# A change to a kernel

A Trainium2 kernel in raw Bass. Each change is traced through the code before it is run; then its result is given, and at the end why.

## The inputs

From the reference program:

~~~python
kernel_name = 'mk_prb_d1_jaxref_r8_2b4651'
_drawn_inputs = setup_inputs
def setup_inputs(seed: int=0):
    np.random.seed(seed)
    _w = jnp.asarray
    def _L0_attn_setup():
        import jax, jax.numpy as jnp
        import numpy as np
        B, N, D, H = (4, 512, 128, 16)
        HD = D // H
        def _kernel(x):
            return jax.nn.elu(x) + 1.0
        key = jax.random.key(seed)
        k1, k2, k3, k4 = jax.random.split(key, 4)
        x = jax.random.normal(k1, (B, N, D), dtype=jnp.float32)
        w_qkv = jax.random.normal(k2, (3 * D, D), dtype=jnp.float32) * (1.0 / np.sqrt(D))
        w_out = jax.random.normal(k3, (D, D), dtype=jnp.float32) * (1.0 / np.sqrt(D))
        b_out = jax.random.normal(k4, (D,), dtype=jnp.float32) * 0.01
        return {'x': x, 'w_qkv': w_qkv, 'w_out': w_out, 'b_out': b_out}
    _L0_attn_in = _L0_attn_setup()
    def _L0_ffn_setup():
        import jax, jax.numpy as jnp
        import numpy as np
        TOP_K = 2
        key = jax.random.key(seed)
        ks = jax.random.split(key, 5)
        B, S, H, I, E = (4, 256, 128, 512, 8)
        scale_hi = (2.0 / (H + I)) ** 0.5
        scale_he = (2.0 / (H + E)) ** 0.5
        return {'x': jax.random.normal(ks[0], (B, S, H), dtype=jnp.float32), 'router_w': jax.random.normal(ks[1], (E, H), dtype=jnp.float32) * scale_he, 'gate_w': jax.random.normal(ks[2], (E, I, H), dtype=jnp.float32) * scale_hi, 'up_w': jax.random.normal(ks[3], (E, I, H), dtype=jnp.float32) * scale_hi, 'down_w': jax.random.normal(ks[4], (E, H, I), dtype=jnp.float32) * scale_hi}
    _L0_ffn_in = _L0_ffn_setup()
    _d = {'L0_attn_x': _L0_attn_in['x'], 'L0_attn_w_qkv': _L0_attn_in['w_qkv'], 'L0_attn_w_out': _L0_attn_in['w_out'], 'L0_attn_b_out': _L0_attn_in['b_out'], 'L0_ffn_router_w': _L0_ffn_in['router_w'], 'L0_ffn_gate_w': _L0_ffn_in['gate_w'], 'L0_ffn_up_w': _L0_ffn_in['up_w'], 'L0_ffn_down_w': _L0_ffn_in['down_w']}
    _x0 = _d['L0_attn_x']
    _d['L0_attn_x'] = jax.random.normal(jax.random.fold_in(jax.random.key(seed), 1), (4, 512, 128), dtype=_x0.dtype)
    del _x0
    return _d
def setup_inputs(seed=0):
    import zlib
    import numpy as np
    out = dict(_drawn_inputs(seed))
    spreads = {}
    factors = {'L0_attn_b_out': 5.642}
    for name, (base, spread) in spreads.items():
        noise = np.random.default_rng([zlib.crc32(name.encode()), seed]).standard_normal(out[name].shape)
        drawn = base * np.exp(spread * noise) if base else spread * noise
        out[name] = jnp.asarray(drawn.astype(out[name].dtype))
    for name, factor in factors.items():
        out[name] = (out[name] * factor).astype(out[name].dtype)
    return out
~~~

## The kernel

This version passes the check below. Parts that the changes do not touch are left out, as marked.

~~~python
from contextlib import ExitStack
import numpy as np
import concourse.bass as bass
from concourse import mybir
F32 = mybir.dt.float32
F16 = mybir.dt.float16
I32 = mybir.dt.int32
U32 = mybir.dt.uint32
ALU = mybir.AluOpType
ACT = mybir.ActivationFunctionType
AX_X = mybir.AxisListType.X
P = 128
D = 128
NBATCH, SEQ = 4, 512
T = NBATCH * SEQ
NT = T // P
TPB = SEQ // P
H, HD = 16, 8
E, I = 8, 512
IC = I // P
TOP = 2
NS = (TOP * T + E * (P - 1)) // P
RING = 3
NR = NS // RING
NWORD = RING + 2
assert NR * RING == NS
LN_EPS, Z_EPS = 1e-5, 1e-6
TAKEN = 1e30
NO_ROW = 2 * TOP * T
_SIZES = dict(ident=P, upper=P, ones=P, prefix=P, total=E, rev=E, tiles=NS, lanes=P, steps=NT,
              below=E * E, code=TOP * NT, heads=D)
COL, _at = {}, 0
for _name, _n in _SIZES.items():
    COL[_name] = (_at, _at + _n)
    _at += _n
NCONST = _at
WARM = 4
def constants():
    c = np.zeros((P, NCONST), np.float32)
    p = np.arange(P)
    def put(name, value):
        c[:, COL[name][0]:COL[name][1]] = value
    put("ident", np.eye(P))
    put("upper", p[:, None] < p[None, :])
    put("ones", 1.0)
    tile, expert = p // E, p % E
    put("prefix", (expert[:, None] == expert) & (tile[:, None] < tile))
    put("total", expert[:, None] == np.arange(E))
    put("rev", E - np.arange(E))
    put("tiles", np.arange(NS))
    put("lanes", p)
    put("steps", P * np.arange(NT))
    put("below", (np.arange(E)[None, :] < np.arange(E)[:, None]).reshape(-1))
    token = P * np.arange(NT)[None, :] + p[:, None] + 1
    put("code", np.concatenate([-token, token], 1))
    put("heads", (p[:, None] // HD) == (p[None, :] // HD))
    return c
def moe_attention_block(nc, x, wqkv, wout, bout, router, gate, up, down, const, out):
    with ExitStack() as ctx:
        def sb(name, shape, dt=F32):
            return ctx.enter_context(nc.sbuf_tensor(name, shape, dt))
        def sem(name):
            return ctx.enter_context(nc.semaphore(name))
        bank = [ctx.enter_context(nc.psum_tensor(f"bank{n}", [P, 512], F32)) for n in range(8)]
        xn_rows = nc.dram_tensor("xn_rows", (T, D), F32, kind="Internal").ap()
        expert_rows = nc.dram_tensor("expert_rows", (TOP * T, D), F32, kind="Internal").ap()
        X = sb("X", [P, NT, D])
        XN = sb("XN", [P, NT, D])
        XNT = sb("XNT", [P, T])
# ... lines 70 to 76 left out
        K = sb("K", [P, NCONST])
# ... lines 78 to 83 left out
        rs = sb("rs", [P, NT])
        ek = sb("ek", [P, 2, SEQ])
        rk = sb("rk", [P, 2, SEQ])
        eq = sb("eq", [P, 2, SEQ])
        rq = sb("rq", [P, 2, SEQ])
        PK = sb("PK", [P, NBATCH, SEQ])
        PQ = sb("PQ", [P, NBATCH, SEQ])
        V1 = sb("V1", [P, NT, D + 1])
        KVD = sb("KVD", [P, NBATCH, 2, D])
        eps = sb("eps", [P, 1])
        den = sb("den", [P, 2, SEQ])
        OT = sb("OT", [P, 2, SEQ])
        XB = sb("XB", [P, NT, D])
        top = sb("top", [P, TOP, NT])
        L2 = sb("L2", [P, NT, E])
        Ls = sb("Ls", [P, NT, E])
        Ex = sb("Ex", [P, NT, E])
# ... lines 101 to 105 left out
        OH = sb("OH", [P, TOP, NT, E])
        M16 = sb("M16", [P, NT * E], F16)
        psum2 = sb("psum2", [P, NT])
        WT = sb("WT", [P, TOP, NT, E])
# ... lines 110 to 125 left out
        tiles16 = sb("tiles16", [P, NS, TOP * NT], F16)
        lanes16 = sb("lanes16", [P, P, TOP * NT], F16)
        code16 = sb("code16", [P, TOP * NT], F16)
        OHcode = sb("OHcode", [P, NS, TOP * NT], F16)
        OHlo = sb("OHlo", [P, P, TOP * NT], F16)
        code = sb("code_of_slot", [P, NS])
# ... lines 132 to 134 left out
        IDX = sb("IDX", [P, NS, 2], U32)
# ... lines 136 to 144 left out
        XG = sb("XG", [P, RING, D])
        XGT = sb("XGT", [P, RING, P])
        SG = sb("SG", [P, I])
        HG = sb("HG", [P, I])
        HT = sb("HT", [P, I])
        Y = sb("Y", [P, RING, D])
        Y01 = sb("Y01", [P, TOP, NT, D])
        def k_(name, n=None):
            a, b = COL[name]
            return K[:, a:b]
        def over_tiles(ap, n=NT):
            return ap.unsqueeze(1).to_broadcast([P, n, E])
        def over_experts(ap, n=NT):
            return ap.unsqueeze(2).to_broadcast([P, n, E])
        x_loaded = [sem(f"x_loaded{q}") for q in range(NBATCH)]
        const_loaded = sem("const_loaded")
# ... lines 161 to 169 left out
        xt_made = sem("xt_made")
        xt_copied = sem("xt_copied")
        consts16 = sem("consts16")
        logits_made = sem("logits_made")
        shifted = sem("shifted")
        exp_ready = sem("exp_ready")
        chosen = sem("chosen")
        tot_made = sem("tot_made")
        tot_copied = sem("tot_copied")
        rank_made = sem("rank_made")
        weights_ready = sem("weights_ready")
        sumw_made = sem("sumw_made")
        tables_ready = sem("tables_ready")
        onehot_ready = sem("onehot_ready")
        code_made = sem("code_made")
        index_ready = sem("index_ready")
        word_ready = sem("word_ready")
        mean_step = sem("mean_step")
        den_made = sem("den_made")
        den_taken = sem("den_taken")
        inverted = sem("inverted")
        eps_ready = sem("eps_ready")
        k_made = sem("k_made")
        v_made = sem("v_made")
        q_made = sem("q_made")
        k_taken = sem("k_taken")
        negative = sem("negative")
        k_terms = sem("k_terms")
        q_terms = sem("q_terms")
        v_taken = sem("v_taken")
        q_taken = sem("q_taken")
        phik_ready = sem("phik_ready")
        phiq_ready = sem("phiq_ready")
        v_ones = sem("v_ones")
        kv_made = sem("kv_made")
        kv_ready = sem("kv_ready")
        num_made = sem("num_made")
        o_ready = sem("o_ready")
        proj_made = sem("proj_made")
        proj_added = sem("proj_added")
        xb_ready = sem("xb_ready")
        gathered = [sem(f"gathered{r}") for r in range(RING)]
        scattered = [sem(f"scattered{r}") for r in range(RING)]
        indices_copied = sem("indices_copied")
        xgt_made = sem("xgt_made")
# ... lines 215 to 227 left out
        out_stored = sem("out_stored")
        x_d = x.rearrange("(q c p) d -> q p c d", p=P, c=TPB)
        xn_d = xn_rows.rearrange("(q c p) d -> q p c d", p=P, c=TPB)
        er_d = expert_rows.rearrange("(k q c p) d -> k q p c d", k=TOP, p=P, c=TPB)
        out_d = out.rearrange("(q c p) d -> q p c d", p=P, c=TPB)
        def quarter(buf, q):
            return buf[:, q * TPB:(q + 1) * TPB, :]
        def turn_bank(q):
            return bank[6 + q % 2]
        def kv_bank(b):
            return bank[5][:, b * (D + 1):(b + 1) * (D + 1)] if b < 3 else bank[2][:, 0:D + 1]
        def num_bank(b):
            return bank[(7, 4)[b % 2]]
        def den_bank(b):
            return bank[(6, 0)[b % 2]]
        def proj_bank(b):
            return bank[(1, 2)[b % 2]]
        block = ctx.enter_context(nc.Block())
        @block.sync
        def _(sp):
            for q in range(0, NBATCH, 2):
                sp.dma_start(quarter(X, q), x_d[q]).then_inc(x_loaded[q], 16)
            sp.dma_start(Wr[:], router).then_inc(attn_weights_loaded, 16)
            sp.dma_start(Wqkv[:], wqkv).then_inc(attn_weights_loaded, 16)
            sp.dma_start(Wout[:], wout).then_inc(attn_weights_loaded, 16)
            sp.dma_start(Bout[:], bout.partition_broadcast(P)).then_inc(attn_weights_loaded, 16)
            sp.dma_start(Wg[:], gate).then_inc(gate_loaded, 16)
            sp.dma_start(Wu[:], up).then_inc(up_loaded, 16)
            sp.dma_start(Wd[:], down).then_inc(down_loaded, 16)
            for r in range(RING):
                sp.wait_ge(scattered[r], 16 * NR)
            for q in range(NBATCH):
                sp.dma_start(quarter(Y01[:, 0], q), er_d[0, q]).then_inc(first_loaded[q], 16)
            for q in range(NBATCH):
                sp.wait_ge(final_ready, q + 1)
                sp.dma_start(out_d[q], quarter(X, q)).then_inc(out_stored, 16)
            sp.wait_ge(out_stored, 16 * NBATCH)
        @block.scalar
        def _(act):
            for q in range(1, NBATCH, 2):
                act.dma_start(quarter(X, q), x_d[q]).then_inc(x_loaded[q], 16)
            act.dma_start(K[:], const).then_inc(const_loaded, 16)
            act.wait_ge(var_ready, 1)
            nc.scalar.activation(std[:], var[:], ACT.Sqrt).then_inc(std_ready, 1)
            for q in range(NBATCH):
                act.wait_ge(xt_made, q + 1)
                nc.scalar.copy(XNT[:, q * SEQ:(q + 1) * SEQ], turn_bank(q)[:]).then_inc(xt_copied, 1)
                act.wait_ge(xn_ready, (q + 1) * TPB)
                act.dma_start(xn_d[q], quarter(XN, q)).then_inc(xn_stored, 16)
            taken = [0]
            def phi_terms(source, ez, rz, done, done_value, b):
                if b >= 2:
                    act.wait_ge(done_value, b - 1)
                nc.scalar.activation(ez[:, b % 2], source, ACT.Relu, scale=-1.0).then_inc(negative, 1)
                taken[0] += 1
                nc.scalar.activation(rz[:, b % 2], source, ACT.Relu).then_inc(done[0], 1)
                act.wait_ge(negative, taken[0])
                nc.scalar.activation(ez[:, b % 2], ez[:, b % 2], ACT.Exp, scale=-1.0).then_inc(done[1], 1)
            for b in range(NBATCH):
                act.wait_ge(k_made, b + 1)
                phi_terms(bank[0][:], ek, rk, (k_taken, k_terms), phik_ready, b)
                act.wait_ge(v_made, b + 1)
                nc.scalar.copy(V1[:, b * TPB:(b + 1) * TPB, 0:D],
                               bank[1][:].rearrange("p (c d) -> p c d", d=D)).then_inc(v_taken, 1)
                act.wait_ge(q_made, b + 1)
                phi_terms(bank[2][:], eq, rq, (q_taken, q_terms), phiq_ready, b)
                if b == 0:
                    act.wait_ge(shifted, 1)
                    nc.scalar.activation(Ex[:], Ls[:], ACT.Exp).then_inc(exp_ready, 1)
            nc.scalar.preload_act_table(ACT.Silu)
            act.wait_ge(eps_ready, 1)
            for b in range(NBATCH):
                act.wait_ge(den_made, b + 1)
                if b >= 2:
                    act.wait_ge(o_ready, b - 1)
                nc.scalar.activation(den[:, b % 2], den_bank(b)[:], ACT.Identity,
                                     bias=eps[:]).then_inc(den_taken, 1)
            def activate(s, first=False):
                act.wait_ge(gate_made, s + 1)
                if not first:
                    act.wait_ge(hidden_ready, s)
                nc.scalar.activation(SG[:], bank[0][:], ACT.Silu).then_inc(silu_ready, 1)
                act.wait_ge(ht_made, s + 1)
                if not first:
                    act.wait_ge(y_made, s)
                nc.scalar.copy(HT[:], bank[2][:]).then_inc(ht_copied, 1)
            activate(0, first=True)
            with act.Fori(1, NS) as s:
                activate(s)
            for q in range(NBATCH):
                if q == 0:
                    for r in range(RING):
                        act.wait_ge(scattered[r], 16 * NR)
                act.dma_start(quarter(Y01[:, 1], q), er_d[1, q]).then_inc(second_loaded[q], 16)
        @block.gpsimd
        def _(pool):
            nc.gpsimd.memset(V1[:, :, D:D + 1], 1.0).then_inc(v_ones, 1)
            nc.gpsimd.memset(eps[:], Z_EPS).then_inc(eps_ready, 1)
            pool.wait_ge(const_loaded, 16)
            nc.gpsimd.tensor_copy(upper16[:], k_("upper"))
            nc.gpsimd.tensor_copy(ones16[:], k_("ones"))
            nc.gpsimd.tensor_copy(prefix16[:], k_("prefix"))
            nc.gpsimd.tensor_copy(total16[:], k_("total")).then_inc(consts16, 1)
            pool.wait_ge(consts16, 1)
            for q in range(NBATCH):
                pool.wait_ge(x_loaded[q], 16)
            pool.wait_ge(attn_weights_loaded, 64)
            nc.gpsimd.tensor_tensor(XB[:], X[:], Bout[:].unsqueeze(1).to_broadcast([P, NT, D]),
                                    ALU.add).then_inc(xb_ready, 1)
            def phi(b):
                for terms, ez, rz, to, done in ((k_terms, ek, rk, PK, phik_ready),
                                                (q_terms, eq, rq, PQ, phiq_ready)):
                    pool.wait_ge(terms, b + 1)
                    nc.gpsimd.tensor_tensor(to[:, b], ez[:, b % 2], rz[:, b % 2], ALU.add).then_inc(done, 1)
            for b in range(NBATCH):
                phi(b)
            pool.wait_ge(index_ready, 1)
            pool.wait_ge(xn_stored, 16 * NBATCH)
            def gather(r, tile):
                nc.gpsimd.tensor_copy(gidx[:, r], IDX[:, tile, 0:1]).then_inc(indices_copied, 1)
                pool.wait_ge(indices_copied, 1)
                nc.gpsimd.indirect_dma_start(
                    XG[:, r], None, xn_rows, bass.IndirectOffsetOnAxis(gidx[:, r], 0)).then_inc(gathered[r], 16)
                pool.sem_clear(indices_copied)
            def scatter(r, tile):
                nc.gpsimd.tensor_copy(sidx[:, r], IDX[:, tile, 1:2]).then_inc(indices_copied, 1)
                pool.wait_ge(indices_copied, 1)
                nc.gpsimd.indirect_dma_start(
                    expert_rows, bass.IndirectOffsetOnAxis(sidx[:, r], 0), Y[:, r], None,
                    bounds_check=TOP * T - 1, oob_is_err=False).then_inc(scattered[r], 16)
                pool.sem_clear(indices_copied)
            for r in range(RING):
                gather(r, slice(r, r + 1))
            with pool.Fori(0, NR - 1) as i:
                for r in range(RING):
                    s = i * RING + r
                    pool.wait_ge(xgt_made, s + 1)
                    gather(r, bass.ds(s + RING, 1))
                    pool.wait_ge(y_ready, s + 1)
                    scatter(r, bass.ds(s, 1))
            for r in range(RING):
                s = NS - RING + r
                pool.wait_ge(y_ready, s + 1)
                scatter(r, slice(s, s + 1))
            for r in range(RING):
                pool.wait_ge(scattered[r], 16 * NR)
        @block.vector
        def _(dve):
            steps = [0]
            def step(ins):
                steps[0] += 1
                ins.then_inc(dve_step, 1)
                dve.wait_ge(dve_step, steps[0])
# ... lines 381 to 388 left out
            step(last)
            v.tensor_scalar(var[:], mv[:, :, 1], LN_EPS, None, ALU.add).then_inc(var_ready, 1)
            dve.wait_ge(std_ready, 1)
            step(v.reciprocal(rstd[:], std[:]))
            step(v.tensor_tensor(newt[:], rstd[:], rstd[:], ALU.mult))
            step(v.tensor_tensor(newt[:], newt[:], var[:], ALU.mult))
            step(v.tensor_scalar(newt[:], newt[:], -0.5, 1.5, ALU.mult, ALU.add))
            step(v.tensor_tensor(rs[:], rstd[:], newt[:], ALU.mult))
            for t in range(NT):
                v.tensor_scalar(XN[:, t], X[:, t], mv[:, t, 0:1], rs[:, t:t + 1],
                                ALU.subtract, ALU.mult).then_inc(xn_ready, 1)
            dve.wait_ge(const_loaded, 16)
            v.tensor_copy(tiles16[:], k_("tiles").unsqueeze(2).to_broadcast([P, NS, TOP * NT]))
            v.tensor_copy(code16[:], k_("code"))
            v.tensor_copy(lanes16[:], k_("lanes").unsqueeze(2).to_broadcast(
                [P, P, TOP * NT])).then_inc(tables_ready, 1)
            dve.wait_ge(logits_made, NBATCH)
            L = bank[3][:, 0:NT * E].rearrange("p (t e) -> p t e", e=E)
            step(v.tensor_reduce(top[:, 0], L, AX_X, ALU.max))
            def choose(k, logits):
                step(v.tensor_tensor(cand[:], logits, over_experts(top[:, k]), ALU.is_ge))
                step(v.tensor_tensor(cand[:], cand[:], over_tiles(k_("rev")), ALU.mult))
                step(v.tensor_reduce(mark[:], cand[:], AX_X, ALU.max))
                step(v.tensor_tensor(OH[:, k], over_tiles(k_("rev")), over_experts(mark[:]), ALU.is_equal))
            choose(0, L)
            step(v.scalar_tensor_tensor(L2[:], OH[:, 0], -TAKEN, L, ALU.mult, ALU.add))
            step(v.tensor_reduce(top[:, 1], L2[:], AX_X, ALU.max))
            choose(1, L2[:])
            v.tensor_tensor(M16[:].rearrange("p (t e) -> p t e", e=E), OH[:, 0], OH[:, 1],
                            ALU.add).then_inc(chosen, 1)
            v.tensor_tensor(Ls[:], L, over_experts(top[:, 0]), ALU.subtract).then_inc(shifted, 1)
            dve.wait_ge(tot_made, 1)
# ... lines 421 to 428 left out
            step(v.reciprocal(psum2[:], psum2[:]))
            v.tensor_tensor(WTs[:], WTs[:], over_experts(psum2[:]), ALU.mult).then_inc(weights_ready, 1)
            dve.wait_ge(rank_made, 1)
            v.tensor_copy(cnt[:], bank[4][:, P:P + E])
            step(v.tensor_tensor(gt[:], bank[4][:, P:P + E].unsqueeze(2).to_broadcast([P, E, NT]),
                                 k_("steps").unsqueeze(1).to_broadcast([P, E, NT]), ALU.is_gt))
            step(v.tensor_reduce(ntile[:], gt[:], AX_X, ALU.add))
            step(v.tensor_tensor(basep[:], ntile[:].unsqueeze(1).to_broadcast([P, E, E]),
                                 k_("below").rearrange("p (a b) -> p a b", b=E), ALU.mult))
            step(v.tensor_reduce(base[:], basep[:], AX_X, ALU.add))
            step(v.scalar_tensor_tensor(slot[:], over_tiles(base[:]), float(P),
                                        bank[4][:, 0:P].rearrange("p (t e) -> p t e", e=E),
                                        ALU.mult, ALU.add))
            step(v.tensor_tensor(WT[:], OH[:], slot[:].unsqueeze(1).to_broadcast([P, TOP, NT, E]), ALU.mult))
            step(v.tensor_reduce(pos[:], WT[:], AX_X, ALU.add))
            step(v.tensor_copy(posi[:], pos[:].rearrange("p k t -> p (k t)")))
            v.tensor_scalar(hilo[:, 0], posi[:], 7, None, ALU.arith_shift_right)
            step(v.tensor_scalar(hilo[:, 1], posi[:], P - 1, None, ALU.bitwise_and))
            step(v.tensor_copy(hilo16[:], hilo[:]))
            dve.wait_ge(tables_ready, 1)
            step(v.tensor_tensor(OHcode[:], tiles16[:], hilo16[:, 0:1].to_broadcast([P, NS, TOP * NT]),
                                 ALU.is_equal))
            v.tensor_tensor(OHcode[:], OHcode[:], code16[:].unsqueeze(1).to_broadcast([P, NS, TOP * NT]),
                            ALU.mult)
            v.tensor_tensor(OHlo[:], lanes16[:], hilo16[:, 1:2].to_broadcast([P, P, TOP * NT]),
                            ALU.is_equal).then_inc(onehot_ready, 1)
            def mean_weight(j):
                if j == 0:
                    dve.wait_ge(sumw_made, 1)
                    v.tensor_reduce(sumw[:], bank[7][:, 0:NT * E].rearrange("p (t e) -> p e t", e=E),
                                    AX_X, ALU.add).then_inc(mean_step, 1)
                    return
                dve.wait_ge(mean_step, j)
                if j == 1:
                    ins = v.tensor_scalar(cnt[:], cnt[:], 1.0, None, ALU.max)
                elif j == 2:
                    ins = v.reciprocal(cnt[:], cnt[:])
                elif j == 3:
                    ins = v.tensor_tensor(meanw[:], sumw[:], cnt[:], ALU.mult)
                elif j == 4:
                    ins = v.tensor_scalar(eid[:, 1:NS + 1], eid[:, 1:NS + 1], -1.0, float(E), ALU.mult, ALU.add)
                elif j == 5:
                    ins = v.tensor_tensor(ge[:], over_tiles(k_("rev"), NS), over_experts(eid[:, 1:NS + 1], NS),
                                          ALU.is_equal)
                elif j == 6:
                    ins = v.tensor_tensor(ge[:], ge[:], over_tiles(meanw[:], NS), ALU.mult)
                else:
                    ins = v.tensor_reduce(scale[:], ge[:], AX_X, ALU.add)
                ins.then_inc(mean_step, 1)
            def kv_blocks(b):
                dve.wait_ge(kv_made, max(b, NBATCH - 2) + 1)
                kv = kv_bank(b)
                v.tensor_tensor(KVD[:, b, 0], kv[:, 0:D], k_("heads"), ALU.mult)
                v.tensor_tensor(KVD[:, b, 1], kv[:, D:D + 1].to_broadcast([P, D]), k_("heads"),
                                ALU.mult).then_inc(kv_ready, 1)
            for b in range(NBATCH):
                kv_blocks(b)
            mean_weight(0)
            dve.wait_ge(code_made, 1)
            step(v.tensor_copy(code[:], bank[3][:, P:P + NS]))
            step(v.scalar_tensor_tensor(row1[:], code[:], -1.0, code[:], ALU.mult, ALU.max))
            v.tensor_scalar(IDX[:, :, 0], row1[:], -1.0, 0.0, ALU.add, ALU.max)
            v.tensor_scalar(second[:], code[:], 0.0, float(T), ALU.is_gt, ALU.mult)
            step(v.tensor_scalar(pad[:], code[:], 0.0, float(NO_ROW), ALU.is_equal, ALU.mult))
            step(v.scalar_tensor_tensor(row1[:], row1[:], -1.0, second[:], ALU.add, ALU.add))
            v.tensor_tensor(IDX[:, :, 1], row1[:], pad[:], ALU.add).then_inc(index_ready, 1)
            step(v.tensor_tensor(ge[:], k_("tiles").unsqueeze(2).to_broadcast([P, NS, E]),
                                 over_tiles(base[:], NS), ALU.is_ge))
            step(v.memset(eid[:], 0.0))
            step(v.tensor_reduce(eid[:, 1:NS + 1], ge[:], AX_X, ALU.add))
            step(v.tensor_scalar(eid[:, 1:NS + 1], eid[:, 1:NS + 1], -1.0, None, ALU.add))
            def nth(m):
                return eid[:, m:m + (NR - 1) * RING + 1:RING]
            step(v.tensor_copy(words[:], nth(NWORD - 1)))
            for m in range(NWORD - 2, -1, -1):
                step(v.scalar_tensor_tensor(words[:], words[:], float(E), nth(m), ALU.mult, ALU.add))
            v.tensor_copy(word[:], words[:]).then_inc(word_ready, 1)
            def divide(b):
                dve.wait_ge(den_taken, b + 1)
                v.reciprocal(den[:, b % 2], den[:, b % 2]).then_inc(inverted, 1)
                mean_weight(2 * b + 1)
                dve.wait_ge(inverted, b + 1)
                dve.wait_ge(num_made, b + 1)
                if b >= 2:
                    dve.wait_ge(proj_made, b - 1)
                v.tensor_tensor(OT[:, b % 2], num_bank(b)[:], den[:, b % 2], ALU.mult).then_inc(o_ready, 1)
                if b + 1 < NBATCH:
                    mean_weight(2 * b + 2)
            def add_projection(b):
                if b == 0:
                    dve.wait_ge(xb_ready, 1)
                dve.wait_ge(proj_made, b + 1)
                v.tensor_tensor(quarter(X, b), quarter(XB, b),
                                proj_bank(b)[:].rearrange("p (c d) -> p c d", d=D),
                                ALU.add).then_inc(proj_added, 1)
            for b in range(NBATCH):
                divide(b)
# ... lines 526 to 528 left out
            def rows_copied(n, s):
                dve.wait_ge(xgt_made, s + 1)
                v.tensor_copy(XGT[:, n], bank[3][:, 0:P]).then_inc(xgt_copied, 1)
            def hidden(s, first=False):
                dve.wait_ge(silu_ready, s + 1)
                dve.wait_ge(up_made, s + 1)
                if not first:
                    dve.wait_ge(ht_made, s)
                v.tensor_tensor(HG[:], SG[:], bank[1][:], ALU.mult).then_inc(hidden_ready, 1)
            def result(r, s, turn, tile):
                dve.wait_ge(y_made, s + 1)
                if turn is not None:
                    dve.wait_ge(scattered[r], turn * 16)
                v.tensor_scalar(Y[:, r], bank[4][:, 0:D], scale[:, tile], None,
                                ALU.mult).then_inc(y_ready, 1)
            def turn(i, first=False, last=False):
                for r in range(RING):
                    s = i * RING + r
                    if not last or r + 2 < RING:
                        rows_copied((r + 2) % RING, s + 2)
                    if not last or r + 1 < RING:
                        hidden(s + 1)
                    result(r, s, None if first else i,
                           slice(s, s + 1) if first or last else bass.ds(s, 1))
# ... lines 553 to 560 left out
            for q in range(NBATCH):
                dve.wait_ge(first_loaded[q], 16)
                v.tensor_tensor(quarter(X, q), quarter(X, q), quarter(Y01[:, 0], q),
                                ALU.add).then_inc(final_step, 1)
                dve.wait_ge(final_step, q + 1)
                dve.wait_ge(second_loaded[q], 16)
                v.tensor_tensor(quarter(X, q), quarter(X, q), quarter(Y01[:, 1], q),
                                ALU.add).then_inc(final_ready, 1)
        @block.tensor
        def _(pe):
            mm, tp = nc.tensor.matmul, nc.tensor.transpose
            ident = k_("ident")
            pe.wait_ge(const_loaded, 16)
            for _ in range(WARM):
                mm(bank[7][:], ident, K[:, 0:512], start=True, stop=True)
            def turn_in(q):
                if q >= 2:
                    pe.wait_ge(xt_copied, q - 1)
                for c in range(TPB):
                    t = q * TPB + c
                    pe.wait_ge(xn_ready, t + 1)
                    last = tp(turn_bank(q)[:, c * P:(c + 1) * P], XN[:, t], ident)
                last.then_inc(xt_made, 1)
            def logits(q):
                pe.wait_ge(attn_weights_loaded, 64)
                pe.wait_ge(xt_copied, q + 1)
                for t in range(q * TPB, (q + 1) * TPB):
                    last = mm(bank[3][:, t * E:(t + 1) * E], XNT[:, t * P:(t + 1) * P], Wr[:],
                              start=True, stop=True)
                last.then_inc(logits_made, 1)
            def project(b, n):
                if n == 0:
                    if b:
                        pe.wait_ge(q_taken, b)
                    mm(bank[2][:], Wqkv[:, 0:D], XNT[:, b * SEQ:(b + 1) * SEQ],
                       start=True, stop=True).then_inc(q_made, 1)
                    return
                taken, made = ((k_taken, k_made), (v_taken, v_made))[n - 1]
                if b:
                    pe.wait_ge(taken, b)
                for c in range(TPB):
                    t = b * TPB + c
                    last = mm(bank[n - 1][:, c * P:(c + 1) * P], XNT[:, t * P:(t + 1) * P],
                              Wqkv[:, n * D:(n + 1) * D], start=True, stop=True)
                last.then_inc(made, 1)
            def kv_sum(b):
                pe.wait_ge(phik_ready, b + 1)
                pe.wait_ge(v_taken, b + 1)
                if b == 0:
                    pe.wait_ge(v_ones, 1)
                if b == NBATCH - 1:
                    pe.wait_ge(q_taken, NBATCH)
                for c in range(TPB):
                    last = mm(kv_bank(b), PK[:, b, c * P:(c + 1) * P], V1[:, b * TPB + c],
                              start=(c == 0), stop=(c == TPB - 1))
                last.then_inc(kv_made, 1)
            turn_in(0)
            turn_in(1)
            logits(0)
            turn_in(2)
            project(0, 1)
            logits(1)
            turn_in(3)
            project(0, 2)
            logits(2)
            project(0, 0)
            logits(3)
            project(1, 1)
            pe.wait_ge(chosen, 1)
            pe.wait_ge(consts16, 1)
            mm(bank[7][:, 256:384], M16[:], ones16[:], start=True, stop=True).then_inc(tot_made, 1)
            mm(bank[4][:, 0:P], upper16[:], M16[:], start=True, stop=False)
            project(1, 2)
            pe.wait_ge(tot_copied, 1)
            mm(bank[4][:, 0:P], tot16[:], prefix16[:], start=False, stop=True)
            mm(bank[4][:, P:P + E], tot16[:], total16[:], start=True, stop=True).then_inc(rank_made, 1)
            project(1, 0)
            kv_sum(0)
# ... lines 639 to 642 left out
            mm(bank[7][:, 0:NT * E], k_("ones"), WTs[:].rearrange("p t e -> p (t e)"),
               start=True, stop=True).then_inc(sumw_made, 1)
            kv_sum(1)
            project(3, 1)
# ... lines 647 to 650 left out
            pe.wait_ge(onehot_ready, 1)
            for c in range(TOP * NT):
                last = mm(bank[3][:, P:P + NS], OHlo[:, :, c], OHcode[:, :, c],
                          start=(c == 0), stop=(c == TOP * NT - 1))
            last.then_inc(code_made, 1)
            def divide(b):
                pe.wait_ge(kv_ready, NBATCH)
                pe.wait_ge(phiq_ready, b + 1)
                if b == 0:
                    pe.wait_ge(mean_step, 1)
                if b >= 2:
                    pe.wait_ge(o_ready, b - 1)
                mm(den_bank(b)[:], KVD[:, b, 1], PQ[:, b], start=True, stop=True).then_inc(den_made, 1)
                mm(num_bank(b)[:], KVD[:, b, 0], PQ[:, b], start=True, stop=True).then_inc(num_made, 1)
            def project_out(b):
                pe.wait_ge(o_ready, b + 1)
                if b >= 2:
                    pe.wait_ge(proj_added, b - 1)
                for c in range(TPB):
                    last = mm(proj_bank(b)[:, c * P:(c + 1) * P], OT[:, b % 2, c * P:(c + 1) * P],
                              Wout[:], start=True, stop=True)
                last.then_inc(proj_made, 1)
            divide(0)
            divide(1)
            for b in range(NBATCH):
                project_out(b)
                if b + 2 < NBATCH:
                    divide(b + 2)
            def rows_turned(r, s, turn, first=False):
                pe.wait_ge(gathered[r], turn * 16 + 16)
                if not first:
                    pe.wait_ge(xgt_copied, s)
                tp(bank[3][:, 0:P], XG[:, r], ident).then_inc(xgt_made, 1)
            def gate_up(made, taken, n, weights, r, s, e, first=False):
                pe.wait_ge(xgt_copied, s + 1)
                if not first:
                    pe.wait_ge(taken, s)
                mm(bank[n][:], XGT[:, r], weights[:, bass.ds(e * I, I)],
                   start=True, stop=True).then_inc(made, 1)
            def hidden_turned(s, first):
                pe.wait_ge(hidden_ready, s + 1)
                if not first:
                    pe.wait_ge(ht_copied, s)
                for c in range(IC):
                    last = tp(bank[2][:, c * P:(c + 1) * P], HG[:, c * P:(c + 1) * P], ident)
                last.then_inc(ht_made, 1)
            def lower(s, e, first=False):
                pe.wait_ge(ht_copied, s + 1)
                if not first:
                    pe.wait_ge(y_ready, s)
                for c in range(IC):
                    last = mm(bank[4][:, 0:D], HT[:, c * P:(c + 1) * P],
                              Wd[:, bass.ds(e * I + c * D, D)], start=(c == 0), stop=(c == IC - 1))
                last.then_inc(y_made, 1)
            def experts_of(n):
                w = pe.value_load(word[0:1, n], min_val=0, max_val=E ** NWORD - 1)
                return [(w // E ** m) % E for m in range(NWORD)]
# ... lines 708 to 739 left out
def kernel(L0_attn_x, L0_attn_w_qkv, L0_attn_w_out, L0_attn_b_out, L0_ffn_router_w, L0_ffn_gate_w,
           L0_ffn_up_w, L0_ffn_down_w):
    import concourse.bacc as bacc
    from concourse.bass_utils import run_bass_kernel_spmd
    def laid(a, shape=None):
        a = np.ascontiguousarray(a)
        return a if shape is None else a.reshape(shape)
# ... lines 747 to 758 left out
    args = [nc.dram_tensor(name, a.shape, F32, kind="ExternalInput").ap() for name, a in arrays.items()]
    out = nc.dram_tensor("out", (T, D), F32, kind="ExternalOutput").ap()
# ... lines 761 to 764 left out
~~~

## The check

Each version is built for the chip and then run in the instruction-level simulator with its race detector on. The run must end, and the outputs must be finite and agree with the reference within bounds. A version can fail by a data race, a semaphore race, a deadlock, NaN or inf, wrong values, a read of memory that it has not written, or a refusal by the build. The simulator fills memory that was never written with NaN and refuses most reads of bytes that still belong to an earlier tile. The race detector takes semaphore waits and drains, with what follows from them, as order. Queue order serves between TensorE's matmuls and transposes, except in the row-tile case below; on another engine it does not order a compute instruction's write after an earlier compute instruction's read, whatever the distance. It also counts as data races, when nothing orders them, two engines on one PSUM bank and 32-partition quadrant, reads included; two matmuls from different row tiles of one tiling mode into one bank and quadrant; and two Pool instructions in which different Q7 cores both read or both write the same 16 partitions, the cores being counted from each operand's start partition. A wait on an engine's compute instruction covers its earlier compute instructions. Most reads of SBUF or PSUM bytes last written under another tensor's name are refused, padding included.

## Change 1, to the kernel above

~~~diff
--- before.py
+++ after.py
@@ -28,7 +28,7 @@
 TAKEN = 1e30
 NO_ROW = 2 * TOP * T
 _SIZES = dict(ident=P, upper=P, ones=P, prefix=P, total=E, rev=E, tiles=NS, lanes=P, steps=NT,
-              below=E * E, code=TOP * NT, heads=D)
+              below=E * E, code=TOP * NT, heads=D, headsel=H)
 COL, _at = {}, 0
 for _name, _n in _SIZES.items():
     COL[_name] = (_at, _at + _n)
@@ -54,6 +54,7 @@
     token = P * np.arange(NT)[None, :] + p[:, None] + 1
     put("code", np.concatenate([-token, token], 1))
     put("heads", (p[:, None] // HD) == (p[None, :] // HD))
+    put("headsel", (p[:, None] // HD) == np.arange(H))
     return c
 def moe_attention_block(nc, x, wqkv, wout, bout, router, gate, up, down, const, out):
     with ExitStack() as ctx:
@@ -89,9 +90,11 @@
         PK = sb("PK", [P, NBATCH, SEQ])
         PQ = sb("PQ", [P, NBATCH, SEQ])
         V1 = sb("V1", [P, NT, D + 1])
-        KVD = sb("KVD", [P, NBATCH, 2, D])
-        eps = sb("eps", [P, 1])
-        den = sb("den", [P, 2, SEQ])
+        KVD = sb("KVD", [P, NBATCH, D])
+        KSD = sb("KSD", [P, NBATCH, H])
+        den = sb("den", [P, 2, TPB, H])
+        z = sb("z", [P, 2, TPB, H])
+        O = sb("O", [P, 2, TPB, D])
         OT = sb("OT", [P, 2, SEQ])
         XB = sb("XB", [P, NT, D])
         top = sb("top", [P, TOP, NT])
@@ -179,16 +182,16 @@
         rank_made = sem("rank_made")
         weights_ready = sem("weights_ready")
         sumw_made = sem("sumw_made")
-        tables_ready = sem("tables_ready")
+        lanes_ready = sem("lanes_ready")
+        tiles_ready = sem("tiles_ready")
         onehot_ready = sem("onehot_ready")
         code_made = sem("code_made")
         index_ready = sem("index_ready")
         word_ready = sem("word_ready")
         mean_step = sem("mean_step")
         den_made = sem("den_made")
-        den_taken = sem("den_taken")
+        den_ready = sem("den_ready")
         inverted = sem("inverted")
-        eps_ready = sem("eps_ready")
         k_made = sem("k_made")
         v_made = sem("v_made")
         q_made = sem("q_made")
@@ -205,6 +208,8 @@
         kv_ready = sem("kv_ready")
         num_made = sem("num_made")
         o_ready = sem("o_ready")
+        ot_made = sem("ot_made")
+        ot_copied = sem("ot_copied")
         proj_made = sem("proj_made")
         proj_added = sem("proj_added")
         xb_ready = sem("xb_ready")
@@ -233,15 +238,17 @@
         def quarter(buf, q):
             return buf[:, q * TPB:(q + 1) * TPB, :]
         def turn_bank(q):
-            return bank[6 + q % 2]
+            return bank[4 + q]
         def kv_bank(b):
-            return bank[5][:, b * (D + 1):(b + 1) * (D + 1)] if b < 3 else bank[2][:, 0:D + 1]
+            return bank[(5, 0)[b // 2]][:, b % 2 * (D + 1):(b % 2 + 1) * (D + 1)]
         def num_bank(b):
             return bank[(7, 4)[b % 2]]
         def den_bank(b):
-            return bank[(6, 0)[b % 2]]
+            return bank[(6, 2)[b % 2]]
+        def ot_bank(b):
+            return bank[(5, 3)[b % 2]]
         def proj_bank(b):
-            return bank[(1, 2)[b % 2]]
+            return bank[b % 2]
         block = ctx.enter_context(nc.Block())
         @block.sync
         def _(sp):
@@ -269,11 +276,17 @@
             act.dma_start(K[:], const).then_inc(const_loaded, 16)
             act.wait_ge(var_ready, 1)
             nc.scalar.activation(std[:], var[:], ACT.Sqrt).then_inc(std_ready, 1)
+            act.wait_ge(const_loaded, 16)
+            nc.scalar.copy(lanes16[:], k_("lanes").unsqueeze(2).to_broadcast(
+                [P, P, TOP * NT])).then_inc(lanes_ready, 1)
             for q in range(NBATCH):
                 act.wait_ge(xt_made, q + 1)
                 nc.scalar.copy(XNT[:, q * SEQ:(q + 1) * SEQ], turn_bank(q)[:]).then_inc(xt_copied, 1)
                 act.wait_ge(xn_ready, (q + 1) * TPB)
                 act.dma_start(xn_d[q], quarter(XN, q)).then_inc(xn_stored, 16)
+            nc.scalar.copy(code16[:], k_("code"))
+            nc.scalar.copy(tiles16[:], k_("tiles").unsqueeze(2).to_broadcast(
+                [P, NS, TOP * NT])).then_inc(tiles_ready, 1)
             taken = [0]
             def phi_terms(source, ez, rz, done, done_value, b):
                 if b >= 2:
@@ -295,13 +308,11 @@
                     act.wait_ge(shifted, 1)
                     nc.scalar.activation(Ex[:], Ls[:], ACT.Exp).then_inc(exp_ready, 1)
             nc.scalar.preload_act_table(ACT.Silu)
-            act.wait_ge(eps_ready, 1)
             for b in range(NBATCH):
-                act.wait_ge(den_made, b + 1)
+                act.wait_ge(ot_made, b + 1)
                 if b >= 2:
-                    act.wait_ge(o_ready, b - 1)
-                nc.scalar.activation(den[:, b % 2], den_bank(b)[:], ACT.Identity,
-                                     bias=eps[:]).then_inc(den_taken, 1)
+                    act.wait_ge(proj_made, b - 1)
+                nc.scalar.copy(OT[:, b % 2], ot_bank(b)[:]).then_inc(ot_copied, 1)
             def activate(s, first=False):
                 act.wait_ge(gate_made, s + 1)
                 if not first:
@@ -322,7 +333,6 @@
         @block.gpsimd
         def _(pool):
             nc.gpsimd.memset(V1[:, :, D:D + 1], 1.0).then_inc(v_ones, 1)
-            nc.gpsimd.memset(eps[:], Z_EPS).then_inc(eps_ready, 1)
             pool.wait_ge(const_loaded, 16)
             nc.gpsimd.tensor_copy(upper16[:], k_("upper"))
             nc.gpsimd.tensor_copy(ones16[:], k_("ones"))
@@ -398,10 +408,6 @@
                 v.tensor_scalar(XN[:, t], X[:, t], mv[:, t, 0:1], rs[:, t:t + 1],
                                 ALU.subtract, ALU.mult).then_inc(xn_ready, 1)
             dve.wait_ge(const_loaded, 16)
-            v.tensor_copy(tiles16[:], k_("tiles").unsqueeze(2).to_broadcast([P, NS, TOP * NT]))
-            v.tensor_copy(code16[:], k_("code"))
-            v.tensor_copy(lanes16[:], k_("lanes").unsqueeze(2).to_broadcast(
-                [P, P, TOP * NT])).then_inc(tables_ready, 1)
             dve.wait_ge(logits_made, NBATCH)
             L = bank[3][:, 0:NT * E].rearrange("p (t e) -> p t e", e=E)
             step(v.tensor_reduce(top[:, 0], L, AX_X, ALU.max))
@@ -445,11 +451,12 @@
             v.tensor_scalar(hilo[:, 0], posi[:], 7, None, ALU.arith_shift_right)
             step(v.tensor_scalar(hilo[:, 1], posi[:], P - 1, None, ALU.bitwise_and))
             step(v.tensor_copy(hilo16[:], hilo[:]))
-            dve.wait_ge(tables_ready, 1)
+            dve.wait_ge(tiles_ready, 1)
             step(v.tensor_tensor(OHcode[:], tiles16[:], hilo16[:, 0:1].to_broadcast([P, NS, TOP * NT]),
                                  ALU.is_equal))
             v.tensor_tensor(OHcode[:], OHcode[:], code16[:].unsqueeze(1).to_broadcast([P, NS, TOP * NT]),
                             ALU.mult)
+            dve.wait_ge(lanes_ready, 1)
             v.tensor_tensor(OHlo[:], lanes16[:], hilo16[:, 1:2].to_broadcast([P, P, TOP * NT]),
                             ALU.is_equal).then_inc(onehot_ready, 1)
             def mean_weight(j):
@@ -476,13 +483,13 @@
                     ins = v.tensor_reduce(scale[:], ge[:], AX_X, ALU.add)
                 ins.then_inc(mean_step, 1)
             def kv_blocks(b):
-                dve.wait_ge(kv_made, max(b, NBATCH - 2) + 1)
+                dve.wait_ge(kv_made, 2 * (b // 2) + 2)
                 kv = kv_bank(b)
-                v.tensor_tensor(KVD[:, b, 0], kv[:, 0:D], k_("heads"), ALU.mult)
-                v.tensor_tensor(KVD[:, b, 1], kv[:, D:D + 1].to_broadcast([P, D]), k_("heads"),
+                v.tensor_tensor(KVD[:, b], kv[:, 0:D], k_("heads"), ALU.mult)
+                v.tensor_tensor(KSD[:, b], kv[:, D:D + 1].to_broadcast([P, H]), k_("headsel"),
                                 ALU.mult).then_inc(kv_ready, 1)
-            for b in range(NBATCH):
-                kv_blocks(b)
+            kv_blocks(0)
+            kv_blocks(1)
             mean_weight(0)
             dve.wait_ge(code_made, 1)
             step(v.tensor_copy(code[:], bank[3][:, P:P + NS]))
@@ -503,17 +510,25 @@
             for m in range(NWORD - 2, -1, -1):
                 step(v.scalar_tensor_tensor(words[:], words[:], float(E), nth(m), ALU.mult, ALU.add))
             v.tensor_copy(word[:], words[:]).then_inc(word_ready, 1)
+            kv_blocks(2)
+            kv_blocks(3)
             def divide(b):
-                dve.wait_ge(den_taken, b + 1)
-                v.reciprocal(den[:, b % 2], den[:, b % 2]).then_inc(inverted, 1)
+                dve.wait_ge(den_made, b + 1)
+                v.tensor_scalar(den[:, b % 2], den_bank(b)[:, 0:TPB * H].rearrange("p (c h) -> p c h", h=H),
+                                Z_EPS, None, ALU.add).then_inc(den_ready, 1)
                 mean_weight(2 * b + 1)
+                dve.wait_ge(den_ready, b + 1)
+                v.reciprocal(z[:, b % 2], den[:, b % 2]).then_inc(inverted, 1)
+                if b + 1 < NBATCH:
+                    mean_weight(2 * b + 2)
                 dve.wait_ge(inverted, b + 1)
                 dve.wait_ge(num_made, b + 1)
                 if b >= 2:
-                    dve.wait_ge(proj_made, b - 1)
-                v.tensor_tensor(OT[:, b % 2], num_bank(b)[:], den[:, b % 2], ALU.mult).then_inc(o_ready, 1)
-                if b + 1 < NBATCH:
-                    mean_weight(2 * b + 2)
+                    dve.wait_ge(ot_made, b - 1)
+                v.tensor_tensor(O[:, b % 2].rearrange("p c (h d) -> p c h d", d=HD),
+                                num_bank(b)[:].rearrange("p (c h d) -> p c h d", c=TPB, d=HD),
+                                z[:, b % 2].unsqueeze(3).to_broadcast([P, TPB, H, HD]),
+                                ALU.mult).then_inc(o_ready, 1)
             def add_projection(b):
                 if b == 0:
                     dve.wait_ge(xb_ready, 1)
@@ -574,8 +589,6 @@
             for _ in range(WARM):
                 mm(bank[7][:], ident, K[:, 0:512], start=True, stop=True)
             def turn_in(q):
-                if q >= 2:
-                    pe.wait_ge(xt_copied, q - 1)
                 for c in range(TPB):
                     t = q * TPB + c
                     pe.wait_ge(xn_ready, t + 1)
@@ -608,23 +621,22 @@
                 pe.wait_ge(v_taken, b + 1)
                 if b == 0:
                     pe.wait_ge(v_ones, 1)
-                if b == NBATCH - 1:
-                    pe.wait_ge(q_taken, NBATCH)
+                if b >= 2:
+                    pe.wait_ge(k_taken, NBATCH)
                 for c in range(TPB):
                     last = mm(kv_bank(b), PK[:, b, c * P:(c + 1) * P], V1[:, b * TPB + c],
                               start=(c == 0), stop=(c == TPB - 1))
                 last.then_inc(kv_made, 1)
             turn_in(0)
             turn_in(1)
+            turn_in(2)
             logits(0)
-            turn_in(2)
+            turn_in(3)
+            for q in range(1, NBATCH):
+                logits(q)
             project(0, 1)
-            logits(1)
-            turn_in(3)
             project(0, 2)
-            logits(2)
             project(0, 0)
-            logits(3)
             project(1, 1)
             pe.wait_ge(chosen, 1)
             pe.wait_ge(consts16, 1)
@@ -660,10 +672,23 @@
                     pe.wait_ge(mean_step, 1)
                 if b >= 2:
                     pe.wait_ge(o_ready, b - 1)
-                mm(den_bank(b)[:], KVD[:, b, 1], PQ[:, b], start=True, stop=True).then_inc(den_made, 1)
-                mm(num_bank(b)[:], KVD[:, b, 0], PQ[:, b], start=True, stop=True).then_inc(num_made, 1)
+                for c in range(TPB):
+                    last = mm(den_bank(b)[:, c * H:(c + 1) * H], PQ[:, b, c * P:(c + 1) * P], KSD[:, b],
+                              start=True, stop=True)
+                last.then_inc(den_made, 1)
+                for c in range(TPB):
+                    last = mm(num_bank(b)[:, c * P:(c + 1) * P], PQ[:, b, c * P:(c + 1) * P], KVD[:, b],
+                              start=True, stop=True)
+                last.then_inc(num_made, 1)
+            def turn_out(b):
+                pe.wait_ge(o_ready, b + 1)
+                if b >= 2:
+                    pe.wait_ge(ot_copied, b - 1)
+                for c in range(TPB):
+                    last = tp(ot_bank(b)[:, c * P:(c + 1) * P], O[:, b % 2, c], ident)
+                last.then_inc(ot_made, 1)
             def project_out(b):
-                pe.wait_ge(o_ready, b + 1)
+                pe.wait_ge(ot_copied, b + 1)
                 if b >= 2:
                     pe.wait_ge(proj_added, b - 1)
                 for c in range(TPB):
@@ -673,9 +698,10 @@
             divide(0)
             divide(1)
             for b in range(NBATCH):
-                project_out(b)
+                turn_out(b)
                 if b + 2 < NBATCH:
                     divide(b + 2)
+                project_out(b)
             def rows_turned(r, s, turn, first=False):
                 pe.wait_ge(gathered[r], turn * 16 + 16)
                 if not first:
~~~

### Trace

1. The hunks in order:
   - The constants gain `headsel=H`, 16 columns of K.
   - SBUF: KVD becomes [P,4,128]. KSD, z and O are new, den shrinks and eps goes.
   - Semaphores: `tables_ready` splits into `lanes_ready` and `tiles_ready`. `den_taken` becomes `den_ready`. `eps_ready` goes. `ot_made` and `ot_copied` are new.
   - Banks: `turn_bank` 4..7; `kv_bank` 5,5,0,0; `den_bank` 6/2; `ot_bank` 5/3; `proj_bank` 0/1.
   - ACT: copies lanes16, code16 and tiles16, and copies OT in place of the den evacuation.
   - Pool: the eps memset goes.
   - DVE: the table copies go, the waits split, `kv_blocks` is regrouped and `divide` rewritten.
   - PE: the `xt_copied` wait in `turn_in` goes. In `kv_sum` the wait `q_taken >= NBATCH` is replaced by `k_taken >= NBATCH` for b>=2. Logits come earlier, `divide` runs by chunk, and `turn_out` is added.

2. Constants and space. `headsel` is a [128,16] mask, `put` fills it, and it sits last in K, so older columns keep their places and `K[:, 0:512]` is unaffected. The host array lines are left out. Per-partition bytes: KVD loses 2048, KSD adds 256, den loses 3584, z adds 512, O adds 4096, eps loses 4, K gains 64: a net loss of 708.

3. Tables on ACT. Is each table written before its read? `lanes16` is copied after `const_loaded` reaches 16, and OHlo waits `lanes_ready`. `code16` precedes `tiles16` on ACT, and the latter increments `tiles_ready`, awaited before OHcode; a wait on the later instruction covers the earlier one. SBUF-to-SBUF fp16 output with a zero-step source is an ordinary ACT copy. Closed.

4. `turn_in` without its wait. Banks 4,5,6,7 for q=0..3 are distinct, so no transpose overwrites a bank that ACT still reads. WARM writes bank 7 earlier on TensorE. `logits(3)` waits `xt_copied >= 4`, so bank 4 (upper16), bank 7 (tot) and bank 5 (kv) are written after all four ACT copies. PE reaches `logits(0)` after three turns, needing only xn_ready 12; ACT's copy 0 needs xt_made 1. No cycle.

5. `kv_sum` and `kv_bank`. b=0,1 occupy bank 5 columns 0..257; b=2,3 the same columns of bank 0. Each accumulation group closes before the next `start`, so clearing bits over the bank does no harm. Bank 0 was the K projection bank: its readers are the two Relus of `phi_terms`, the second incrementing `k_taken`. `pe.wait_ge(k_taken, NBATCH)` covers both. The calls kv_sum(2) and kv_sum(3) are in partly left out lines; `project(3, 1)` is printed just after kv_sum(1), so `k_taken` can reach 4 if kv_sum(2) comes later, which is their natural place. `kv_blocks(0)` and (1) wait kv_made 2, (2) and (3) wait 4, so DVE does not read a bank PE is still filling.

6. What did the removed `pe.wait_ge(q_taken, NBATCH)` protect? Formerly kv_bank(3) was bank 2, the Q projection bank. It is no longer used by kv, but the new `den_bank(1)` is `bank[2]`. Bank 2's last reader before the attention division is ACT at b=3: `phi_terms(bank[2][:], eq, rq, (q_taken, q_terms), ...)`, both Relus reading after `q_made >= 4`. Its next writer is PE `divide(1)`: `mm(den_bank(b)[:, c * H:(c + 1) * H], ...)`. Is there an order between them?

7. Waits that PE has passed at divide(1):
   - `kv_ready >= 4`
   - `phiq_ready >= 2`
   - from divide(0): `mean_step >= 1`, `phiq_ready >= 1`
   - `onehot_ready >= 1`
   - from kv_sum(3): `phik_ready >= 4`, `v_taken >= 4`, `k_taken >= 4`
   - from project(3,0): `q_taken >= 3`

   The condition `if b >= 2: pe.wait_ge(o_ready, b - 1)` does not apply at b=1.

8. Does any of them imply `q_taken = 4`? ACT's order at b=3 is K Relus, K Exp, the V copy (`v_taken` 4), then wait `q_made` 4 and the Q Relus. `v_taken >= 4` thus covers everything up to the V copy and stops before the Q reads. `phik_ready` 4 comes from Pool after `k_terms >= 4`, ACT's K Exp at b=3, also before the Q reads; Pool's earlier work reaches only phiq_ready 3. `phiq_ready >= 2` covers Q of b=1. `kv_ready` 4 follows kv_made 4 on DVE, which follows the same PE waits. `mean_step` 1 follows `sumw_made`, earlier on PE. On the DVE side, the code and word steps depend on `code_made`, a PE matter. None reaches ACT's Q Relus of b=3.

9. Could an unprinted line supply it? The eight unprinted lines of the PE stream must hold the three projections of batch 2, the wait for the weights, two projections of batch 3 and kv_sum(2), kv_sum(3). A `q_taken` wait for 4 there would have made the deleted one needless. On the printed lines the order rests solely on the deleted wait. The old kernel's bank-2 writers were kv_sum(3), behind that wait, and proj_bank(1), later in the same PE stream.

10. Is it a conflict by the check's terms? Same bank 2, all four quadrants, PE write against ACT read: the Trainium skill's PSUM page says hardware does not arbitrate this, and that colliding reads mostly return wrong data. The write at columns 0..63 also overlaps Q bytes that the Relus read. The check counts unordered access whatever the actual timing, so PE's delay behind the onehot matmuls and DVE's steps gives no order. The finding stands.

11. The rest of the new pipeline, banks first. Bank 6 is reused at divide(2) after o_ready 1, which follows DVE's den read. Bank 7 at divide(0) is behind mean_step 1. Bank 5 for ot(0) follows o_ready 1, after the kv reads. Bank 3 for ot(1) follows DVE's `code` copy, also before o_ready. Bank 0 for proj(0) follows `ot_copied` 1, itself after DVE's kv reads. Bank 1 for proj(1) was read by V copies, covered by v_taken 4.

12. Buffers: den and z at b=2 follow `den_made` 3, which lies behind o_ready 1. O at b=2 waits ot_made 1, OT at b=2 waits proj_made 1, ot_bank(2) waits ot_copied 1. `mean_weight` runs 1,2 / 3,4 / 5,6 / 7, each j once.

13. Arithmetic: den[t,h] sums PQ[d,t]·KSD[d,h]; num[t,dv] sums PQ·KVD; O is [token, head·8+d]; its transpose is [d, token], as project_out expects. Z_EPS is added before the reciprocal. The values agree with the old form.

14. Deadlock: PE runs turn_out(0), divide(2), project_out(0), turn_out(1), divide(3), project_out(1). DVE divide(2) needs ot_made 1 and den_made 3, both available after o_ready 1. ACT's copy needs only ot_made. The three lines placing `add_projection` are left out; no cycle shows in the printed ones. gate_up's later use of banks 0 and 1 waits xgt_copied, incremented on DVE in lines written after `add_projection`.

15. Weighing: the one fault found is the unordered pair on bank 2, ACT's Q Relus of batch 3 against the den matmuls of divide(1). It is missing on every schedule as an order, though timing usually separates the two, so values would probably be right. No deadlock, unwritten read or illegal operand appears. The forecast is a data race on PSUM bank 2.

Verdict before the run: it fails with a data race (chance of passing: 8 in 100).

### Result

The version failed with a data race.

~~~text
PsumBankConflict: PSUM bank conflict (core 0): PE WRITE(bank2) and the earlier Activation READ(bank2) both use PSUM bank 2, partitions 0-31, and nothing orders them: the earlier instruction is Activation instruction #43 and engine PE is only synchronized with Activation instructions through #41.
Prior Instruction I-155 : ACT Activation out=[dt.float32@rq_set+512:[[1024, 128], [1, 512]]] in=[dt.float32@bank2_set:[[512, 128], [1, 512]], 0, 1, 0] func=ActivationFunctionType.Relu  update:S[q_taken]++1
Current Instruction I-933 :  PE Matmult wait:S[phiq_ready]>=2 out=[dt.float32@bank2_set:[[512, 128], [1, 16]]] in=[dt.float32@KSD_set+16:[[64, 128], [1, 16]], dt.float32@PQ_set+512:[[2048, 128], [1, 128]]] start_tensor_calc=True stop_tensor_calc=True tile_size=(128, 128) tile_position=(0, 0) 
~~~

## Trying a fix

Steps 6 to 8 found this fault: I-155 is the batch 3 Q Relu behind `q_taken` 4, I-933 the first den matmul of `divide(1)` into bank2, with PE synchronized through Activation #41, not #43. PE needs that `q_taken` wait directly before its new bank 2 writer.

~~~diff
--- before.py
+++ after.py
@@ -671,4 +671,6 @@
                 if b == 0:
                     pe.wait_ge(mean_step, 1)
+                if b == 1:
+                    pe.wait_ge(q_taken, NBATCH)
                 if b >= 2:
                     pe.wait_ge(o_ready, b - 1)
~~~

The fourth `q_taken` increment sits on the later Q Relu and covers the earlier one, so both reads precede `divide(1)`. `divide(3)` is behind `o_ready` 2. A deadlock would need `project(3, 0)` after `divide(1)`, which is unlikely since the left-out projections come earlier. No buffer or semaphore is added. The remaining risk is a second fault hidden in left-out lines; the printed bank and buffer reuses are ordered. Chance of passing: 90 in 100.

The patched version passed the check.

The pass confirms that the added wait orders both Q Relus of batch 3 before `divide(1)`, with no deadlock; the patched version was not run on a chip. It cures the fault and adds no needless order, since PE may not write bank 2 before those reads end. The whole change is kept. The wait could also stand in `kv_sum(3)`. The forecast guessed where the left-out projections stand.

## Why change 1 failed

The check's text decides: two engines on one PSUM bank and quadrant, unordered, are a data race. Before change 1, the deleted wait stood ahead of the matmuls of `kv_sum(3)`, and so before every later bank 2 write in PE's stream. On the chip, the Trainium skill's PSUM page says, an overlap raises `PSUM_COLLISION`; whether the two would overlap in time there is not run.

The trace in hindsight. The forecast before the run was right; steps 6 to 8 decided it and hold.

False: step 1, "Logits come earlier": `logits(0)` stood before `turn_in(2)` and now comes after it. Step 4, "needing only xn_ready 12": PE also waits `const_loaded` at 16 first. Step 9, "The old kernel's bank-2 writers were kv_sum(3)" and `proj_bank(1)`: `project(b, 0)` and `hidden_turned` write it too. Step 14, "ACT's copy needs only ot_made": for b>=2 it also waits `proj_made` at b - 1, as step 12 had it.

Steps 5, 7, 9 and 14 rested on left-out lines; the message settles that no wait there covered the second Relu. The patched version's pass settles the doubts about deadlock, values and operands in the simulator. Step 15's "timing usually separates the two" is a guess.

To carry over. When a change moves buffers between PSUM banks and drops a wait with the old tenant, list the last use, on each other engine, of every bank and quadrant that gets a new writer, and check that the writer's waits reach each of these uses, directly or through a third engine; a wait met by an earlier instruction of that other engine is not enough.
